# A change to a kernel

A Trainium2 kernel in raw Bass. Each change is traced through the code before it is run; then its result is given, and at the end why.

## The inputs

From the reference program:

~~~python
kernel_name = 'mk_seq_postln_d1_jaxref_r4_94fb8f'
~~~

The reference program's inputs, by name, type and shape:

~~~text
L0_attn_x: float32 [4, 1024, 256]
L0_attn_W_attn: float32 [768, 256]
L0_attn_b_attn: float32 [768]
L0_attn_W_proj: float32 [256, 256]
L0_attn_b_proj: float32 [256]
L0_attn_rel_emb: float32 [32, 16]
L0_ffn_gate_w: float32 [2, 256]
L0_ffn_w1: float32 [2, 256, 1024]
L0_ffn_b1: float32 [2, 1024]
L0_ffn_w2: float32 [2, 1024, 256]
L0_ffn_b2: float32 [2, 256]
L0_ffn_sw1: float32 [256, 1024]
L0_ffn_sb1: float32 [1024]
L0_ffn_sw2: float32 [1024, 256]
L0_ffn_sb2: float32 [256]
~~~

## The kernel

This version passes the check below. Parts that the changes do not touch are left out, as marked.

~~~python
from contextlib import ExitStack
import numpy as np
import concourse.bass as bass
from concourse import mybir
F32 = mybir.dt.float32
F32R = mybir.dt.float32r
I32 = mybir.dt.int32
BF16 = mybir.dt.bfloat16
ALU = mybir.AluOpType
ACT = mybir.ActivationFunctionType
AX = mybir.AxisListType
P = 128
B, T, C = 4, 1024, 256
H, D = 16, 16
HID = 1024
E = 2
KC = C // P
TT = 512
NB = TT // P
TILES = B * T // TT
TPB = T // TT
HC = HID // P
UH = 4
UNITS = H // UH
KB = T // P
BUCKETS = 32
WIN = 2 * P
NPART = 2
STACK = 3 * D
GUARD = 2
KROWS = STACK + GUARD
ROWS_H = 64
EPS = 1e-5
ROW = C + 8
# ... lines 35 to 51 left out
def output_pieces():
    summed, out = set(), []
    for s, blocks in enumerate(STEPS):
        pieces = []
        for half, j, q, w, col in blocks:
            at = q
            while at < q + w:
# ... lines 59 to 64 left out
                at = end
# ... lines 66 to 83 left out
def bucket_rows():
# ... lines 85 to 90 left out
    rows = np.zeros((BUCKETS, 3 * P), np.float32)
# ... lines 92 to 94 left out
def build(nc, x, w_attn, b_attn, w_proj, b_proj, rel_emb, gate_w, w1, b1, w2, b2, sw1, sb1, sw2, sb2,
          buckets, out):
    with ExitStack() as ctx:
        def sb(name, shape, dt=F32):
            return ctx.enter_context(nc.sbuf_tensor(name, shape, dt))
        def dram(name, shape, dt):
            return nc.dram_tensor(name, shape, dt, kind="Internal").ap()
        x_tiles = x.rearrange("b t c -> (b t) c").rearrange("(n k p) c -> p n k c", k=NB, p=P)
# ... lines 103 to 105 left out
        ident = sb("ident", [P, P])
        y_at = region(nc, ctx, "y_all", KC * B * T * 4)
        y_t = overlay(nc, "y_t", [P, KC, B * T], F32, y_at)
        wp_hi = sb("wp_hi", [P, KC, C], F32R)
        wp_lo = sb("wp_lo", [P, KC, C], F32R)
        bp_row = sb("bp_row", [P, C])
        slots = ctx.enter_context(nc.psum_tensor("slots", [P, SLOTS, 2, TT], F32))
        o_ps = ctx.enter_context(nc.psum_tensor("o_ps", [P, 2, TT], F32))
# ... lines 114 to 116 left out
        TILE_BYTES = NB * ROW * 4
        work_at = region(nc, ctx, "work", 8 * TILE_BYTES)
        shared_at = region(nc, ctx, "shared", 8 * NB * C * 4)
        v_all = overlay(nc, "v_all", [P, B * KB, C], F32, work_at)
# ... lines 121 to 127 stand in the diff
        shared_raw = overlay(nc, "shared_raw", [P, 2, KC * HID], F32, shared_at + 4 * NB * C * 4)
        with ExitStack() as held:
            bias_t = held.enter_context(nc.sbuf_tensor("bias_t", [P, H, WIN], F32))
            wide = held.enter_context(nc.sbuf_tensor("wide", [1, 1], I32))
            neg_guard = held.enter_context(nc.sbuf_tensor("neg_guard", [P, 1], F32))
            guard_fill = held.enter_context(nc.sbuf_tensor("guard_fill", [P, GUARD, P], F32R))
            k_st = held.enter_context(nc.sbuf_tensor("k_st", [P, 2, UH // 2, T], F32R))
            q_first = held.enter_context(nc.sbuf_tensor("q_first", [P, UH // 2, T], F32R))
            q_second = held.enter_context(nc.sbuf_tensor("q_second", [P, UH // 2, T], F32R))
            v_st = held.enter_context(nc.sbuf_tensor("v_st", [P, UNITS, KB, UH, 2 * D], F32))
            st_ld = [ctx.enter_context(nc.semaphore(f"st_ld{i}")) for i in range(2)]
# ... lines 139 to 178 left out
class Ready:
    def __init__(self, nc, keep):
        def sem(name):
            return keep.enter_context(nc.semaphore(name))
# ... lines 183 to 191 left out
        self.shared_low = sem("shared_low_ready")
# ... lines 193 to 195 left out
def load_parts(sp, q_rows, k_rows, first, k_st, q_st, loaded):
    for side in range(2):
        at = ROWS_H * side
        heads = slice(first + side, first + side + UH - 1, 2)
        sp.dma_start(k_st[at:at + 2 * D].bitcast(F32), k_rows[0:2 * D, heads]).then_inc(loaded, 16)
        sp.dma_start(k_st[at + 2 * D:at + 3 * D].bitcast(F32), k_rows[0:D, heads]).then_inc(loaded, 16)
        sp.dma_start(q_st[at:at + D].bitcast(F32), q_rows[0:D, heads]).then_inc(loaded, 16)
        sp.dma_start(q_st[at + D:at + 3 * D].bitcast(F32), q_rows[0:2 * D, heads]).then_inc(loaded, 16)
def unit_rows(qk_d, b, g):
    rows = qk_d.rearrange("b c n (d h) t -> b c (n d) h t", d=D)
# ... lines 206 to 208 left out
def load_guard(sp, guard_d, b, g, q_st, loaded):
    rows = guard_d[bass.ds(b, 1)].rearrange("o g h t -> (o g) h t")
    for side in range(2):
        at = ROWS_H * side + STACK
        heads = slice(UH * g + side, UH * g + side + UH - 1, 2)
        sp.dma_start(q_st[at:at + GUARD].bitcast(F32), rows[:, heads]).then_inc(loaded, 16)
def region(nc, ctx, name, size):
    at = -(-nc.sbuf_base // 32) * 32
    ctx.enter_context(nc.sbuf_tensor(name, [P, size // 4], F32))
# ... lines 218 to 220 left out
PRODUCTS = [(0, 0), (0, 1), (1, 0)]
# ... lines 222 to 230 left out
def project_in(nc, keep, ready, slots, o_ps, ident, wp_hi, wp_lo, bp_row, v_all, shared_at, y_at, bias_t, wide, neg_guard, guard_fill, qk_d, guard_d, pad_row, rs_at,
               k_st, v_st, q_first, q_second, st_ld, x_tiles, w_attn, b_attn, w_proj, b_proj, rel_emb, buckets):
    HG = H // KC
    with ExitStack() as ctx:
        def sb(name, shape, dt=F32):
            return ctx.enter_context(nc.sbuf_tensor(name, shape, dt))
        def sem(name):
            return keep.enter_context(nc.semaphore(name))
# ... lines 239 to 247 left out
        xt = [sb("xt_hi", [P, TPB, KC, TT], F32R), overlay(nc, "xt_lo", [P, TPB, KC, TT], F32R, rs_at)]
        NC = 2 * KC
        parts = overlay(nc, "parts", [P, 2, NC, NPART, TT], F32R, y_at)
# ... lines 251 to 511 left out
        def tensor(pe):
            def turn(n, t):
                pe.wait_ge(x_ld[t], 16 * (n // TPB + 1) if isinstance(n, int) else 16 * (turn.b + 1))
                if not (isinstance(n, int) and n == 0):
                    pe.wait_ge(xt_l, n)
                if not (isinstance(n, int) and n <= 1):
                    pe.wait_ge(normed, 2 * (n - 1))
                for kc in range(KC):
                    for k in range(NB):
                        ins = pe.transpose(slots[:, 0, kc, P * k:P * k + P], x_in[:, t, k, P * kc:P * kc + P], ident[:, :])
                ins.then_inc(xt_ps, 1)
# ... lines 523 to 605 left out
def exact_maxima(nc, keep, ready, slots, o_ps, ident, bias_t, wide, qk_d, guard_d, q_first, q_second, st_ld, shared_at):
    HG = H // KC
    STEPS_C = HG * KB
    PARTS_DMAS = 8
    with ExitStack() as ctx:
        def sb(name, shape, dt=F32):
            return ctx.enter_context(nc.sbuf_tensor(name, shape, dt))
        def sem(name):
            return keep.enter_context(nc.semaphore(name))
# ... lines 615 to 623 left out
        def sync(sp):
            rows = qk_d.rearrange("b c n (d h) t -> b c (n d) h t", h=HG)
# ... lines 626 to 648 left out
        def vector(dve):
            dve.wait_ge(ready.wide, 1)
            with dve.If(dve.value_load(wide[:, :], min_val=0, max_val=1) != 0):
# ... lines 652 to 659 left out
                with dve.Fori(0, B) as b:
                    with dve.Fori(0, KC) as c:
                        for h in range(HG):
                            for qb in range(KB):
# ... lines 664 to 671 left out
                                dve.tensor_tensor(row[:, first:first + width], row[:, first:first + width],
                                                  bias_q[:, bass.ds(c * HG + h, 1), WIN - width:WIN].rearrange("p o x -> p (o x)"),
                                                  ALU.add).then_inc(added, 1)
# ... lines 675 to 678 left out
                    dve.tensor_scalar(neg[:, :], o_ps[:, 0, 0:P], -1.0, None, ALU.mult).then_inc(neg_ok, 1)
# ... lines 680 to 683 left out
                    dve.tensor_tensor(neg_parts[:, 1], neg[:, :], neg_parts[:, 0].bitcast(F32), ALU.subtract).then_inc(split, 1)
                dve.wait_ge(neg_out, 16 * GUARD * (B + 1))
            dve.sem_inc(ready.decided, 1)
        def tensor(pe):
            pe.wait_ge(ready.wide, 1)
            with pe.If(pe.value_load(wide[:, :], min_val=0, max_val=1) != 0):
# ... lines 690 to 703 left out
                with pe.Fori(0, B) as b:
                    with pe.Fori(0, KC) as c:
                        for h in range(HG):
                            if h % UH == 0:
                                pe.wait_ge(all_ld, 16 * PARTS_DMAS * (2 * (KC * b + c) + h // UH + 1))
                            for qb in range(KB):
                                k = KB * h + qb
                                pe.wait_ge(maxed, STEPS_C * (KC * b + c) + k + 1)
                                for a in range(qb // NB + 1):
                                    w = min(P * (qb + 1) - TT * a, TT)
                                    at = ROWS_H * (h % 2)
# ... lines 715 to 721 left out
                    pe.transpose(o_ps[:, 0, 0:P], most[:, :], ident[:, :]).then_inc(most_ps, 1)
# ... lines 723 to 725 left out
def attend(nc, keep, ready, slots, o_ps, v_all, bias_t, neg_guard, y_t, qk_d, guard_d, k_st, v_st, q_st, st_ld, shared_at,
           shared_w, shared_raw, sw1, sw2, tile, divide, rs_row, xs_d, base_d, pad_row):
    with ExitStack() as ctx:
        def sb(name, shape, dt=F32):
            return ctx.enter_context(nc.sbuf_tensor(name, shape, dt))
        def sem(name):
            return keep.enter_context(nc.semaphore(name))
        probs = sb("probs", [P, PBUFS, 2, TT])
        o_sb = overlay(nc, "o_sb", [P, UNITS, T], F32, shared_at)
        sums, rsums = divide.sums, divide.rsums
# ... lines 736 to 742 stand in the diff
        SB = SU * UNITS
        NEAR_U = len(NEAR_STEPS) * PAIRS
        HG = H // KC
        EVAC1, EVAC0, INVERT = (1, 1), (NSTEP - 1, 1), (0, 1)
        y_out, rs_in, y_norm = divide.y_out, divide.rs_in, divide.y_norm
# ... lines 748 to 750 left out
        def fetch_sums(sp, b):
            sp.wait_ge(rs_out, 16 * (b + 1))
            sp.wait_ge(y_norm, b + 1)
# ... lines 754 to 758 left out
        def sync(sp):
# ... lines 760 to 769 left out
            def move_unit(b, g):
                dst = sp.snap(b * T) if not isinstance(b, int) else b * T
                sp.wait_ge(o_ev, 2 * (UNITS * b + g + 1))
                for j in range(UH):
# ... lines 774 to 785 stand in the diff
                             src.rearrange("(k p) c -> p k c", p=P)).then_inc(sw_ld, 16)
            sp.wait_ge(ready.norms, TILES)
            for t in range(TPB):
# ... lines 789 to 797 stand in the diff
                load_stacks(b, 3)
                if before:
                    fetch_sums(sp, b - 1)
                move_unit(b, 1)
                if after:
                    load_stacks(b + 1, 0)
                if 1 <= b <= 2:
                    load_shared(b - 1)
                move_unit(b, 2)
# ... lines 807 to 818 stand in the diff
        def gpsimd(pool):
            def load_v(b, g):
                src = v_all[:, bass.ds(KB * b, KB), UH * D * g:UH * D * (g + 1)]
                pool.tensor_copy(v_st[:, g, :, :, 0:D], src.rearrange("p k (h d) -> p k h d", d=D)).then_inc(v_in, 1)
            pool.sem_inc(y_norm, 1)
            pool.wait_ge(ready.v, TPB)
# ... lines 825 to 827 left out
            for g in range(1, UNITS):
                load_v(0, g)
            pool.wait_ge(ready.v, TILES)
            def body(b, before, after):
# ... lines 832 to 837 stand in the diff
                    if after:
# ... lines 839 to 850 stand in the diff
                for g in range(UNITS):
                    for s in range(NSTEP):
                        w = sum(x_[3] for x_ in STEPS[s])
                        for pair in range(PAIRS):
                            k = SU * g + PAIRS * s + pair
                            if s in NEAR_STEPS:
                                act.wait_ge(biased, NEAR_U * (UNITS * b + g) + PAIRS * NEAR_STEPS.index(s) + pair + 1)
# ... lines 858 to 862 left out
                            if before or g >= AP_UNITS:
                                nc.scalar.activation(dst, src, ACT.Exp).then_inc(exped, 1)
                            else:
# ... lines 866 to 878 stand in the diff
                if half == 0 and not (isinstance(b, int) and b == 0):
                    dve.wait_ge(y_out[g], 16 * UH * b)
                    dve.wait_ge(sum_in, 16 * UH * b)
# ... lines 882 to 892 stand in the diff
                if (s, pair) == EVAC1:
                    if g >= 1:
                        evacuate(b, g - 1, 1)
                    elif before:
                        evacuate(b - 1, UNITS - 1, 1)
# ... lines 898 to 901 left out
            def body(b, before, after):
                for g in range(UNITS):
                    for s in range(NSTEP):
                        if s in NEAR_STEPS:
                            for pair in range(PAIRS):
# ... lines 907 to 909 left out
                                for col, w, first in near(STEPS[s]):
                                    tile = slots[:, k % SLOTS, :, col:col + w]
                                    ins = dve.tensor_tensor(tile, tile, bias_t[:, h0:h0 + 2, first:first + w], ALU.add)
                                ins.then_inc(biased, 1)
                                between(b, g, s, pair, before, after)
                        else:
                            for pair in range(PAIRS):
# ... lines 917 to 928 stand in the diff
                buf = g % 2
                k = PAIRS * i + pair
                if s == 0 and pair == 0:
# ... lines 932 to 937 left out
                for half, j, q, w, col in STEPS[s]:
                    q0 = TT * half + q
                    for h in range(2):
                        at = ROWS_H * h
# ... lines 942 to 945 left out
            def outputs(b, i, before):
# ... lines 947 to 949 left out
                if s == 0:
                    if i == 0 and not before:
                        pe.wait_ge(ones_ok, 3)
                    pe.wait_ge(v_in, UNITS * b + g + 1)
                pe.wait_ge(exped, SB * b + k + PAIRS)
                for i2, (half, j, q, w, col, first, last) in enumerate(pieces):
                    if first and (before or g):
                        pe.wait_ge(o_ev, 2 * (UNITS * b + g) + half - 1)
# ... lines 958 to 968 left out
            def ahead(b, i, pair, before, after):
                n = UNITS * NSTEP
                if i < n:
                    scores(b, i, pair, not before)
                elif after:
                    scores(b + 1, i - n, pair, False)
            def body(b, before, after):
                for i in range(UNITS * NSTEP):
                    for pair in range(PAIRS):
                        ahead(b, i + 2, pair, before, after)
# ... lines 979 to 985 stand in the diff
        return stage
M = 1 + E
NQ = M * HC
class Division:
    pass
def division(nc, ctx, y_t, rs_row):
    step = Division()
    step.y_out = [ctx.enter_context(nc.semaphore(f"y_out{g}")) for g in range(UNITS)]
    step.sums = ctx.enter_context(nc.sbuf_tensor("sums", [UH * UNITS * KB, P], F32))
    step.rsums = ctx.enter_context(nc.sbuf_tensor("rsums", [UH * UNITS * KB, P], F32))
    step.rs_in = ctx.enter_context(nc.semaphore("rs_in"))
    step.y_norm = ctx.enter_context(nc.semaphore("y_norm"))
    RS_DMAS = 2 * UH
    def batch(pool, b):
        pool.wait_ge(step.rs_in, 16 * RS_DMAS * (b + 1))
        for g in range(UNITS):
            pool.wait_ge(step.y_out[g], 16 * UH * (b + 1))
        y = y_t[:, :, bass.ds(b * T, T)]
        pool.tensor_tensor(y, y, rs_row[:, :, :], ALU.mult).then_inc(step.y_norm, 1)
    step.batch = batch
# ... lines 1006 to 1012 stand in the diff
        return ctx.enter_context(nc.semaphore(name))
    def place(name, i, shape, dt):
        return overlay(nc, name, shape, dt, work_at + TILE_BYTES * i)
    x_sb = [place("x_sb0", 0, [P, NB, C], F32)[:, :, :], sb("x_sb1", [P, NB, C])[:, :, :]]
    x1 = [place(f"x1_{i}", 1 + i, [P, NB, ROW], F32) for i in range(2)]
    base = place("base", 3, [P, NB, C], F32)[:, :, :]
    yh, yl, xt_hi, xt_lo = (place(name, 4 + i, [P, KC, TT], F32R)[:, :, :]
                            for i, name in enumerate(("yh", "yl", "x1t_hi", "x1t_lo")))
# ... lines 1021 to 1024 left out
    b1_c = sb("b1_c", [P, M, HC])
    eps_c = sb("eps_c", [P, 1])
    stats = sb("stats", [P, NB, 6]); mv = sb("mv", [P, NB, 2]); sd = sb("sd", [P, NB]); rstd = sb("rstd", [P, NB])
    two_banks = slots[:, 1]
    ld_b1 = sem("ld_b1")
# ... lines 1030 to 1036 stand in the diff
        for i in range(M):
            pool.dma_start(b1_c[:, i, :], b1_d[i].rearrange("(k p) -> p k", p=P),
                         allow_slow_non_contiguous=True).then_inc(ld_b1, 16)
    def load_x(sp, t):
        if t >= 2:
            sp.wait_ge(r_ok, t - 1)
        sp.dma_start(x_sb[t % 2], x_tiles[:, t]).then_inc(x_ld2[t % 2], 16)
# ... lines 1044 to 1054 stand in the diff
            act.wait_ge(divide.y_norm, B + 1)
# ... lines 1056 to 1085 stand in the diff
        dve.wait_ge(rstd_ok, t + 1)
        r = x1[t % 2][:, :, 0:C]
        for k in range(NB):
            dve.tensor_scalar(r[:, k], r[:, k], mv[:, k, 0:1], rstd[:, k:k + 1], ALU.subtract, ALU.mult
# ... lines 1090 to 1111 stand in the diff
    steps.x1 = x1
    steps.base = base
    steps.y2 = y2
    steps.o_out = o_out
    steps.xs_sb = xs_sb
    steps.bs_sb = bs_sb
    steps.b1_c = b1_c
    steps.ld_b1 = ld_b1
    steps.load_b1 = load_b1
    steps.first_high_y = first_high_y
    steps.xt_hi = xt_hi
    steps.xt_lo = xt_lo
    steps.eps_c = eps_c
    steps.x_tiles = x_tiles
    steps.yh_ok = yh_ok
    steps.yl_ok = yl_ok
    steps.proj_ps = proj_ps
    steps.r_ok = r_ok
    steps.x1_ok = x1_ok
    steps.xt_ps2 = xt_ps2
    steps.xl_ok = xl_ok
    steps.l1_ps = l1_ps
    steps.xs_done = xs_done
    steps.acc_ok = acc_ok
    steps.load_x = load_x
    steps.residual = residual
    steps.low_y = low_y
    steps.high_y = high_y
    steps.root1 = root1
    steps.high_x1 = high_x1
    steps.norm1 = norm1
    steps.norm1_end = norm1_end
# ... lines 1144 to 1149 stand in the diff
    def sb(name, shape, dt=F32):
        return ctx.enter_context(nc.sbuf_tensor(name, shape, dt))
    def sem(name):
        return ctx.enter_context(nc.semaphore(name))
    x1, base, xt_hi, xt_lo = tile.x1, tile.base, tile.xt_hi, tile.xt_lo
    xs_sb, bs_sb = tile.xs_sb, tile.bs_sb
    r_ok, x1_ok, xl_ok, xt_ps2 = tile.r_ok, tile.x1_ok, tile.xl_ok, tile.xt_ps2
    l1_ps, eps_c, b1_c, xs_done, acc_ok = tile.l1_ps, tile.eps_c, tile.b1_c, tile.xs_done, tile.acc_ok
# ... lines 1158 to 1208 left out
    LAST_T = TILES - 1
# ... lines 1210 to 1222 left out
    PROJ_AT, LN1_AT, PLACE_AT = 1, 2, 4
# ... lines 1224 to 1231 left out
    def blocks(u):
        return NB if u < LAST_U else NB // 2
    def cols(t):
        return slice(NB * t, NB * t + NB)
    def sync_start(sp):
        sp.wait_ge(ready.outputs, NSTEP * PAIRS * UNITS * B)
# ... lines 1238 to 1242 left out
    def sync(sp):
# ... lines 1244 to 1280 left out
        sp.wait_ge(tile.yl_ok, TILES)
# ... lines 1282 to 1284 left out
        sp.wait_ge(tile.proj_ps, TILES)
# ... lines 1286 to 1292 left out
        for j in range(EXP_TILES - 2):
# ... lines 1294 to 1296 left out
            sp.wait_ge(l1_ps, HC * (FIRST + j + 1))
            load_weights(j + 2)
            sp.wait_ge(acc_ok, NB * (FIRST + j + 1))
# ... lines 1300 to 1306 stand in the diff
        pool.affine_select(out=before_m[:, :], in_=every_m[:, :], compare_op=ALU.is_gt, fill=0.0, base=0,
                           pattern=[[1, P]], channel_multiplier=-1).then_inc(made, 1)
        pool.iota(token_id[:, :], pattern=[[P, TILES * NB]], base=0, channel_multiplier=1,
                  allow_small_or_imprecise_dtypes=True).then_inc(made, 1)
        pool.iota(tile_start[:, :], pattern=[[TT, TILES]], base=TT // 2, channel_multiplier=0,
                  allow_small_or_imprecise_dtypes=True).then_inc(made, 1)
        for i in range(2):
            pool.memset(x1[i][:, :, C + 1:ROW], 0.0).then_inc(made, 1)
        def scatter(rows, src, t, done):
            for k in range(NB):
                pool.indirect_dma_start(rows[:, :], bass.IndirectOffsetOnAxis(slot_i[:, t % 2, k:k + 1], 0),
# ... lines 1318 to 1353 left out
        for j in range(EXP_TILES):
            if j < 2:
                e = expert[j]
            else:
                e = pool.value_load(expert_i[0:1, j:j + 1], min_val=0, max_val=1)
                pool.wait_ge(hf_ok, HC * (FIRST + j - 1))
# ... lines 1360 to 1366 left out
            pool.tensor_tensor(bs_sb[j % 2][:, 0:nk, :], bs_sb[j % 2][:, 0:nk, :],
                               other_row[:, bass.ds(e, 1), :].to_broadcast([P, nk, C]), ALU.add).then_inc(bs_ok, 1)
# ... lines 1369 to 1371 left out
    def scalar(act):
        act.wait_ge(tile.ld_b1, 16 * M)
        def root2(j):
            act.wait_ge(mv2_ok, NB * (j + 1))
            nc.scalar.activation(sd2[:, :], mv2[:, :, 1], ACT.Sqrt, bias=eps_c[:, 0:1]).then_inc(sd2_ok, 1)
# ... lines 1377 to 1383 stand in the diff
            for q in range(HC):
                n = HC * u + q
                bias = b1_c[:, 0, q:q + 1] if u < FIRST else b1_cur[:, (u - FIRST) % 2, q:q + 1]
# ... lines 1387 to 1389 left out
                w = P * blocks(u)
# ... lines 1391 to 1394 left out
                nc.scalar.activation(h_hi[:, n % 3, 0:w], h_f[:, q % 2, 0:w], ACT.Copy).then_inc(hh_ok, 1)
# ... lines 1396 to 1405 left out
            for n in pieces_after(u):
                act.wait_ge(w_ld[n], 16)
                nc.scalar.activation(piece(n, experts_w[0]), piece(n, experts_raw), ACT.Copy).then_inc(w_hi_ok, 1)
        for k in range(blocks(LAST_U)):
            root2_last(k)
    def vector(dve):
        def gate(t, e):
            if t == 0:
                dve.wait_ge(ld_gate, 16 * E)
            dve.wait_ge(x1_ok, NB * (t + 1))
# ... lines 1416 to 1421 left out
        def count(t):
            dve.wait_ge(score_ok, E * NB * (t + 1))
            dve.tensor_tensor(picked[:, cols(t)], score[:, 1], score[:, 0], ALU.is_gt).then_inc(m_ok, 1)
# ... lines 1425 to 1431 left out
            dve.tensor_copy(x1[t % 2][:, :, C], token_id[:, cols(t)]).then_inc(id_col, 1)
            if t:
                dve.wait_ge(slot_ok, t)
            dve.tensor_tensor(lead[:, :], picked[:, cols(t)], from_end[:, cols(t)], ALU.mult).then_inc(lead_ok, 1)
            for k in range(NB):
                n = NB * t + k
                dve.wait_ge(seen_ok, n + 1)
                dve.tensor_tensor(seen[:, n + 1:n + 2], seen[:, n:n + 1], picked[:, n:n + 1], ALU.add).then_inc(seen_ok, 1)
            dve.wait_ge(lead_ok, 2 * t + 1)
            dve.tensor_tensor(lead[:, :], lead[:, :], token_id[:, cols(t)], ALU.add).then_inc(lead_ok, 1)
        def place(t):
# ... lines 1443 to 1446 left out
            dve.tensor_tensor(slot_i[:, t % 2, :], lead[:, :], place_bank, ALU.subtract).then_inc(slot_ok, 1)
            if t == LAST_T:
# ... lines 1449 to 1455 left out
                dve.tensor_reduce(full[:, 0:1], second[:, 0:TILES], AX.X, ALU.add).then_inc(first_ok, 1)
# ... lines 1457 to 1464 left out
                dve.tensor_scalar(row_f[:, 0:TILES], row_f[:, 0:TILES], -float(TT // 2), None, ALU.add).then_inc(first_ok, 1)
# ... lines 1466 to 1470 left out
        def other_constants():
            dve.wait_ge(ld_row, 16 * M)
            dve.tensor_tensor(base0[:, :], b2_r[:, 0], b2_r[:, 1], ALU.add).then_inc(sum_ok, 1)
            dve.wait_ge(sum_ok, 1)
            dve.tensor_tensor(base0[:, :], base0[:, :], b2_r[:, 2], ALU.add).then_inc(sum_ok, 1)
        def add_part(n):
# ... lines 1477 to 1481 left out
            for i in range(NB):
# ... lines 1483 to 1486 left out
                else:
                    dve.wait_ge(part_ok, HC * e + q)
                    dve.scalar_tensor_tensor(other_row[:, e], chunk, r, other_row[:, e], ALU.mult, ALU.add).then_inc(part_ok, 1)
# ... lines 1490 to 1507 left out
        def norm2(j):
# ... lines 1509 to 1512 left out
            for k in range(NB):
                dve.bn_aggr(mv2[:, k], stats2[:, k]).then_inc(mv2_ok, 1)
# ... lines 1515 to 1523 left out
        def finish():
            j = EXP_TILES - 1
            def sums(k):
                dve.wait_ge(last_ps, k + 1)
                dve.tensor_tensor(y2[:, k], acc_bank[k], bs_sb[j % 2][:, k], ALU.add).then_inc(acc_ok, 1)
                dve.wait_ge(acc_ok, NB * (FIRST + j) + k + 1)
                dve.bn_stats(stats2[:, k], y2[:, k]).then_inc(st2_ok, 1)
                dve.wait_ge(st2_ok, NB * j + k + 1)
                dve.bn_aggr(mv2[:, k], stats2[:, k]).then_inc(mv2_ok, 1)
# ... lines 1533 to 1544 left out
        for u in range(LAST_U + 1):
            for q in range(HC):
# ... lines 1547 to 1567 left out
                if u and q == LN1_AT:
                    for p_ in pieces_after(u - 1):
                        dve.wait_ge(w_hi_ok, p_ + 1)
                        dve.tensor_tensor(piece(p_, experts_w[1]), piece(p_, experts_raw),
                                          piece(p_, experts_w[0]).bitcast(F32), ALU.subtract).then_inc(w_lo_ok, 1)
# ... lines 1573 to 1592 left out
    def tensor(pe):
        def constants():
            pe.wait_ge(one_ok, 1)
            pe.wait_ge(part_ok, E * HC)
            pe.wait_ge(r_ok, CONST_U + 2)
# ... lines 1598 to 1600 left out
        def find_places(t):
# ... lines 1602 to 1604 left out
            pe.wait_ge(xl_ok, t + 1)
            if t < LAST_T:
                pe.wait_ge(r_ok, t + 2)
# ... lines 1608 to 1612 left out
        def turn_rows(j):
            pe.wait_ge(xs_ld[j % 2], 16 * (j // 2 + 1))
            pe.wait_ge(xl_ok, FIRST + j)
            if j == 0:
                pe.wait_ge(route_ok, 2)
            for kc in range(KC):
                for k in range(blocks(FIRST + j)):
                    ins = pe.transpose(slots[:, 1, kc, P * k:P * k + P], xs_sb[j % 2][:, k, P * kc:P * kc + P],
                                       ident[:, :])
            ins.then_inc(xt_ps2, 1)
# ... lines 1623 to 1629 stand in the diff
                    pe.wait_ge(cur_ld[(u - FIRST) % 2], 32 * ((u - FIRST) // 2 + 1))
# ... lines 1631 to 1636 stand in the diff
                                    start=(i == 0 and kc == 0), stop=(i == 2 and kc == KC - 1))
            ins.then_inc(l1_ps, 1)
        def output(u, q, e):
            n = HC * u + q
# ... lines 1641 to 1646 stand in the diff
                for i, (a, w) in enumerate(PRODUCTS):
                    ins = pe.matmul(acc_bank[k], (h_hi, h_lo)[a][:, n % 3, P * k:P * k + P],
                                    w2_chunk(u, w, q, e),
                                    start=(q == 0 and i == 0), stop=(q == HC - 1 and i == 2))
                if u == LAST_U and q == HC - 1:
                    ins.then_inc(last_ps, 1)
            if not (u == LAST_U and q == HC - 1):
                ins.then_inc(l2_done, 1)
        e = None
        for u in range(LAST_U + 1):
            if u >= FIRST:
                e = pe.value_load(expert_i[0:1, u - FIRST:u - FIRST + 1], min_val=0, max_val=1)
            if u == LAST_T:
                find_places(u)
            hidden(u, 0)
            hidden(u, 1)
# ... lines 1663 to 1669 stand in the diff
                    find_places(u)
                if u == CONST_U and q == CONST_AT:
                    pe.wait_ge(slot_ok, u + 1)
                    constants()
                if q == turn_at(u):
# ... lines 1675 to 1678 left out
                    if u < LAST_T:
# ... lines 1680 to 1686 left out
def token(t):
    return bass.ds(t * TT, TT)
# ... lines 1689 to 1706 left out
~~~

## The check

Each version is built for the chip and then run in the instruction-level simulator with its race detector on. The run must end, and the outputs must be finite and agree with the reference within bounds. A version can fail by a data race, a semaphore race, a deadlock, NaN or inf, wrong values, a read of memory that it has not written, or a refusal by the build. The simulator fills memory that was never written with NaN and refuses most reads of bytes that still belong to an earlier tile.

## Change 1, to the kernel above

~~~diff
--- before.py
+++ after.py
@@ -121,7 +121,7 @@
         rs_row = ctx.enter_context(nc.sbuf_tensor("rs_row", [P, KC, T], F32, side="right"))
         rs_at = nc.sbuf_top
         divide = division(nc, ctx, y_t, rs_row)
-        tile = tile_steps(nc, ctx, slots, ident, y_t, wp_hi, wp_lo, bp_row, work_at, TILE_BYTES, x_tiles,
+        tile = tile_steps(nc, ctx, slots, o_ps, ident, y_t, wp_hi, wp_lo, bp_row, work_at, TILE_BYTES, x_tiles,
                           [sb1] + [b1[e] for e in range(E)], divide)
         shared_w = (overlay(nc, "shared_hi", [P, 2, KC * HID], F32R, shared_at),
                     overlay(nc, "shared_lo", [P, 2, KC * HID], F32R, shared_at + 4 * NB * C * 4))
@@ -736,7 +736,7 @@
         rsum_d = nc.dram_tensor("rsum_d", [UH, UNITS, T], F32, kind="Internal").ap()
         ones_ok = ready.ones; v_in = sem("v_in")
         s_ps = sem("s_ps"); biased = sem("biased"); exped = sem("exped"); pv_read = ready.outputs; o_ev = sem("o_ev")
-        sum_in = sem("sum_in")
+        sum_in = sem("sum_in"); sum_first = sem("sum_first")
         rsum_ok = sem("rsum_ok"); rs_out = sem("rs_out")
         sw_ld = sem("sw_ld"); sw_high = sem("sw_high"); sw_low = ready.shared_low
         SU = NSTEP * PAIRS
@@ -774,12 +774,13 @@
                     base = D * (UH * (g % 2) + j)
                     sp.dma_start(y_t[base:base + D, g // 2, bass.ds(dst, T)], o_sb[32 * j:32 * j + D, g, :]
                                  ).then_inc(y_out[g], 16)
-            def move_sums(b):
-                sp.wait_ge(o_ev, 2 * UNITS * (b + 1))
+            def move_sums(b, units, landed):
+                sp.wait_ge(o_ev, 2 * (UNITS * b + units.stop))
                 for j in range(UH):
-                    sp.dma_start(sums[UNITS * KB * j:UNITS * KB * (j + 1), :],
-                                 o_sb[32 * j + D:32 * j + D + 1].rearrange("o g (k q) -> o (g k) q", q=P)
-                                 ).then_inc(sum_in, 16)
+                    at = UNITS * KB * j
+                    sp.dma_start(sums[at + KB * units.start:at + KB * units.stop, :],
+                                 o_sb[32 * j + D:32 * j + D + 1, units].rearrange("o g (k q) -> o (g k) q", q=P)
+                                 ).then_inc(landed, 16)
             def load_shared(i):
                 src = (sw1, sw2)[i]
                 sp.dma_start(shared_raw[:, i].rearrange("p (k c) -> p k c", c=src.shape[1]),
@@ -789,9 +790,13 @@
                 sp.wait_ge(ready.stored[t], 16 * 2 * KC * B)
             def body(b, before, after):
                 if before:
-                    move_sums(b - 1)
+                    move_sums(b - 1, slice(0, UNITS), sum_in)
                     move_unit(b - 1, UNITS - 1)
                 load_stacks(b, 2)
+                if not after:
+                    sp.wait_ge(v_in, UNITS * B)
+                    tile.load_x(sp, 0)
+                    tile.load_x(sp, 1)
                 if before:
                     spread_sums(sp, b - 1)
                 move_unit(b, 0)
@@ -807,12 +812,10 @@
                 if after:
                     load_stacks(b + 1, 1)
                 else:
-                    sp.wait_ge(v_in, UNITS * B)
-                    tile.load_x(sp, 0)
-                    tile.load_x(sp, 1)
+                    move_sums(b, slice(0, UNITS - 1), sum_first)
             batches(sp, B - 1, body)
-            move_sums(B - 1)
             move_unit(B - 1, UNITS - 1)
+            move_sums(B - 1, slice(UNITS - 1, UNITS), sum_in)
         def sync_end(sp):
             spread_sums(sp, B - 1)
             fetch_sums(sp, B - 1)
@@ -832,6 +835,13 @@
                 if before:
                     pool.wait_ge(pv_read, SB * b)
                     load_v(b, UNITS - 1)
+                if not after:
+                    pool.wait_ge(v_in, UNITS * B)
+                    pool.wait_ge(y_norm, 2)
+                    for t in range(TPB):
+                        tile.first_high_y(pool, t)
+                        tile.low_y(pool, t)
+                        tile.residual(pool, t)
                 for g in range(1, UNITS):
                     if g == UNITS - 1 and before:
                         divide.batch(pool, b - 1)
@@ -839,12 +849,17 @@
                         pool.wait_ge(pv_read, SB * b + SU * g)
                         load_v(b + 1, g - 1)
             batches(pool, B - 1, body)
-            pool.wait_ge(v_in, UNITS * B)
-            pool.wait_ge(y_norm, 2)
-            tile.first_high_y(pool)
-            tile.residual(pool, 0)
-            tile.low_y(pool, 0)
-            tile.residual(pool, 1)
+            def split_shared(n, i, cols):
+                pool.tensor_copy(shared_w[0][:, i, cols], shared_raw[:, i, cols]).then_inc(sw_high, 1)
+                pool.wait_ge(sw_high, n)
+                pool.tensor_tensor(shared_w[1][:, i, cols], shared_raw[:, i, cols], shared_w[0][:, i, cols].bitcast(F32), ALU.subtract
+                                   ).then_inc(sw_low, 1)
+            pool.wait_ge(sw_ld, 32)
+            pool.wait_ge(sum_first, 16 * UH)
+            for g in range(UNITS - 1):
+                pool.wait_ge(y_out[g], 16 * UH * B)
+            split_shared(1, 0, slice(0, KC * HID))
+            split_shared(2, 1, slice(0, T))
         def scalar(act):
             act.wait_ge(ready.guard, 1)
             def body(b, before, after):
@@ -866,13 +881,11 @@
                                 nc.scalar.activation(dst, src, ACT.Exp, bias=neg_guard[:, 0:1]).then_inc(exped, 1)
             batches(act, B - 1, body)
             tile.root1(act, 0)
+            tile.high_x1(act, 0, NB)
             act.wait_ge(sw_ld, 32)
-            for g in range(UNITS):
-                act.wait_ge(y_out[g], 16 * UH * B)
+            act.wait_ge(y_out[UNITS - 1], 16 * UH * B)
             act.wait_ge(sum_in, 16 * UH * B)
-            nc.scalar.activation(shared_w[0][:, 0], shared_raw[:, 0], ACT.Copy).then_inc(sw_high, 1)
-            tile.high_x1(act, 0, NB)
-            nc.scalar.activation(shared_w[0][:, 1], shared_raw[:, 1], ACT.Copy).then_inc(sw_high, 1)
+            nc.scalar.activation(shared_w[0][:, 1, T:], shared_raw[:, 1, T:], ACT.Copy).then_inc(sw_high, 1)
         def vector(dve):
             def evacuate(b, g, half):
                 dve.wait_ge(pv_read, SB * b + SU * g + PAIRS * HALF_END[half])
@@ -882,11 +895,13 @@
                 dve.tensor_copy(o_sb[:, g, TT * half:TT * half + TT], o_ps[:, half]).then_inc(o_ev, 1)
             def invert(b):
                 dve.wait_ge(sum_in, 16 * UH * (b + 1))
+                if b == B - 1:
+                    dve.wait_ge(sum_first, 16 * UH)
                 dve.wait_ge(y_norm, b + 1)
                 dve.reciprocal(rsums[:, :], sums[:, :]).then_inc(rsum_ok, 1)
-            def shared_low(i):
-                dve.wait_ge(sw_high, i + 1)
-                dve.tensor_tensor(shared_w[1][:, i], shared_raw[:, i], shared_w[0][:, i].bitcast(F32), ALU.subtract
+            def second_low():
+                dve.wait_ge(sw_high, 3)
+                dve.tensor_tensor(shared_w[1][:, 1, T:], shared_raw[:, 1, T:], shared_w[0][:, 1, T:].bitcast(F32), ALU.subtract
                                   ).then_inc(sw_low, 1)
             dve.wait_ge(ready.bias, 1)
             def between(b, g, s, pair, before, after):
@@ -917,12 +932,13 @@
                                 between(b, g, s, pair, before, after)
             batches(dve, B - 1, body)
             evacuate(B - 1, UNITS - 1, 1)
-            tile.norm1(dve, 0)
+            for side in range(2):
+                tile.first_sum(dve, side)
+            tile.norm1_end(dve, 0)
+            tile.second_sum(dve)
+            tile.low_x1(dve, 0, NB)
+            second_low()
             invert(B - 1)
-            tile.norm1_end(dve, 0)
-            shared_low(0)
-            tile.low_x1(dve, 0, NB)
-            shared_low(1)
         def tensor(pe):
             def scores(b, i, pair, first):
                 g, s = i // NSTEP, i % NSTEP
@@ -979,7 +995,9 @@
                     outputs(b, i, before)
             batches(pe, B - 1, body)
             pe.wait_ge(exped, SB * B)
-            tile.project(pe, 0)
+            tile.project_first(pe)
+            pe.wait_ge(o_ev, 2 * UNITS * B)
+            tile.project_second(pe)
             tile.turn(pe, 0)
         stage = Stage(sync, gpsimd, scalar, vector, tensor)
         stage.sync_end = sync_end
@@ -1006,7 +1024,7 @@
     return step
 class TileSteps:
     pass
-def tile_steps(nc, ctx, slots, ident, y_t, wp_hi, wp_lo, bp_row, work_at, TILE_BYTES, x_tiles, b1_d, divide):
+def tile_steps(nc, ctx, slots, o_ps, ident, y_t, wp_hi, wp_lo, bp_row, work_at, TILE_BYTES, x_tiles, b1_d, divide):
     def sb(name, shape, dt=F32):
         return ctx.enter_context(nc.sbuf_tensor(name, shape, dt))
     def sem(name):
@@ -1030,7 +1048,7 @@
     x_ld2 = [sem("x_ld20"), sem("x_ld21")]; yh_ok = sem("yh_ok"); yl_ok = sem("yl_ok"); xb_ok = sem("xb_ok"); proj_ps = sem("proj_ps")
     r_ok = sem("r_ok"); st_ok = sem("st_ok"); mv_ok = sem("mv_ok"); sd_ok = sem("sd_ok"); rstd_ok = sem("rstd_ok")
     x1_ok = sem("x1_ok"); xt_ps2 = sem("xt_ps2"); xh_ok = sem("xh_ok"); xl_ok = sem("xl_ok")
-    eps_ok = sem("eps_ok")
+    eps_ok = sem("eps_ok"); half_ps = sem("half_ps"); half_r = sem("half_r"); xh_half = sem("xh_half")
     l1_ps = sem("l1_ps")
     xs_done = [sem("xs_done0"), sem("xs_done1")]; acc_ok = sem("acc_ok")
     def load_b1(pool):
@@ -1044,11 +1062,14 @@
     def residual(pool, t):
         pool.wait_ge(x_ld2[t % 2], 16 * (t // 2 + 1))
         pool.tensor_tensor(x_sb[t % 2], x_sb[t % 2], bp_row[:, :].unsqueeze(1).to_broadcast([P, NB, C]), ALU.add).then_inc(xb_ok, 1)
-    def first_high_y(pool):
-        pool.tensor_copy(yh, y_t[:, :, 0:TT]).then_inc(yh_ok, 1)
+    def y_parts(t):
+        return (xt_hi, xt_lo) if t == 1 else (yh, yl)
+    def first_high_y(pool, t):
+        pool.tensor_copy(y_parts(t)[0], y_t[:, :, token(t)]).then_inc(yh_ok, 1)
     def low_y(eng, t):
+        hi, lo = y_parts(t)
         eng.wait_ge(yh_ok, t + 1)
-        eng.tensor_tensor(yl, y_t[:, :, token(t)], yh.bitcast(F32), ALU.subtract).then_inc(yl_ok, 1)
+        eng.tensor_tensor(lo, y_t[:, :, token(t)], hi.bitcast(F32), ALU.subtract).then_inc(yl_ok, 1)
     def high_y(act, t):
         act.wait_ge(proj_ps, t)
         if t * TT == (B - 1) * T:
@@ -1056,30 +1077,51 @@
         nc.scalar.activation(yh, y_t[:, :, token(t)], ACT.Copy).then_inc(yh_ok, 1)
     def root1(act, t):
         act.wait_ge(mv_ok, NB * (t + 1))
+        act.wait_ge(eps_ok, 1)
         nc.scalar.activation(sd[:, :], mv[:, :, 1], ACT.Sqrt, bias=eps_c[:, 0:1]).then_inc(sd_ok, 1)
     def high_x1(act, u, blocks):
         act.wait_ge(xt_ps2, u + 1)
         if u:
             act.wait_ge(l1_ps, HC * u)
+        if u == 0:
+            act.wait_ge(proj_ps, 2)
+            nc.scalar.activation(xt_hi[:, 0], two_banks[:, 0], ACT.Copy).then_inc(xh_half, 1)
+            nc.scalar.activation(xt_hi[:, 1], two_banks[:, 1], ACT.Copy).then_inc(xh_ok, 1)
+            return
         w = P * blocks
         nc.scalar.activation(xt_hi[:, :, 0:w], two_banks[:, :, 0:w], ACT.Copy).then_inc(xh_ok, 1)
+    def moments(dve, t, blocks):
+        for k in blocks:
+            dve.bn_stats(stats[:, k], x1[t % 2][:, k, 0:C]).then_inc(st_ok, 1)
+        dve.wait_ge(st_ok, NB * t + blocks[-1] + 1)
+        for k in blocks:
+            dve.bn_aggr(mv[:, k], stats[:, k]).then_inc(mv_ok, 1)
+    def first_sum(dve, side):
+        blocks = range(NB // 2 * side, NB // 2 * side + NB // 2)
+        rows = slice(blocks.start, blocks.stop)
+        if side == 0:
+            dve.memset(eps_c[:, :], EPS).then_inc(eps_ok, 1)
+            dve.wait_ge(xb_ok, 1)
+        dve.wait_ge(proj_ps if side else half_ps, 1)
+        dve.tensor_tensor(x1[0][:, rows, 0:C], slots[:, 1, side].rearrange("p (k c) -> p k c", c=C), x_sb[0][:, rows], ALU.add
+                          ).then_inc(r_ok if side else half_r, 1)
+        dve.wait_ge(r_ok if side else half_r, 1)
+        moments(dve, 0, blocks)
+    def second_sum(dve):
+        dve.wait_ge(proj_ps, 2)
+        dve.wait_ge(xb_ok, 2)
+        dve.tensor_tensor(x1[1][:, :, 0:C], o_ps[:, :].rearrange("p a (k c) -> p (a k) c", c=C), x_sb[1], ALU.add
+                          ).then_inc(r_ok, 1)
     def norm1(dve, t):
-        if t == 0:
-            dve.memset(eps_c[:, :], EPS).then_inc(eps_ok, 1)
-            dve.wait_ge(eps_ok, 1)
-        dve.wait_ge(proj_ps, t + 1)
-        dve.wait_ge(xb_ok, t + 1)
         if t >= 2:
+            dve.wait_ge(proj_ps, t + 1)
+            dve.wait_ge(xb_ok, t + 1)
             dve.wait_ge(xs_done[t % 2], 16 * NB * (t // 2))
             dve.wait_ge(acc_ok, NB * (t - 1))
-        r = x1[t % 2][:, :, 0:C]
-        dve.tensor_tensor(r, two_banks.rearrange("p a (k c) -> p (a k) c", c=C), x_sb[t % 2], ALU.add).then_inc(r_ok, 1)
+            dve.tensor_tensor(x1[t % 2][:, :, 0:C], two_banks.rearrange("p a (k c) -> p (a k) c", c=C), x_sb[t % 2], ALU.add
+                              ).then_inc(r_ok, 1)
         dve.wait_ge(r_ok, t + 1)
-        for k in range(NB):
-            dve.bn_stats(stats[:, k], r[:, k]).then_inc(st_ok, 1)
-        dve.wait_ge(st_ok, NB * (t + 1))
-        for k in range(NB):
-            dve.bn_aggr(mv[:, k], stats[:, k]).then_inc(mv_ok, 1)
+        moments(dve, t, range(NB))
     def norm1_end(dve, t):
         dve.wait_ge(sd_ok, t + 1)
         dve.reciprocal(rstd[:, :], sd[:, :]).then_inc(rstd_ok, 1)
@@ -1090,22 +1132,38 @@
                               ).then_inc(x1_ok, 1)
     def low_x1(dve, u, blocks):
         w = P * blocks
+        if u == 0:
+            dve.wait_ge(xh_half, 1)
+            dve.tensor_tensor(xt_lo[:, 0], two_banks[:, 0], xt_hi[:, 0].bitcast(F32), ALU.subtract)
+            dve.wait_ge(xh_ok, 1)
+            dve.tensor_tensor(xt_lo[:, 1], two_banks[:, 1], xt_hi[:, 1].bitcast(F32), ALU.subtract).then_inc(xl_ok, 1)
+            return
         dve.wait_ge(xh_ok, u + 1)
         dve.tensor_tensor(xt_lo[:, :, 0:w], two_banks[:, :, 0:w], xt_hi[:, :, 0:w].bitcast(F32), ALU.subtract
                           ).then_inc(xl_ok, 1)
+    def project_blocks(pe, t, blocks, banks):
+        parts = y_parts(t)
+        for k in blocks:
+            for i, (a, w) in enumerate(PRODUCTS):
+                for kc in range(KC):
+                    ins = pe.matmul(banks[:, k // 2, C * (k % 2):C * (k % 2) + C],
+                                    parts[a][:, kc, P * k:P * k + P], (wp_hi, wp_lo)[w][:, kc, :],
+                                    start=(i == 0 and kc == 0), stop=(i == 2 and kc == KC - 1))
+        return ins
     def project(pe, t):
         pe.wait_ge(yl_ok, t + 1)
+        project_blocks(pe, t, range(NB), slots[:, 1]).then_inc(proj_ps, 1)
+    def project_first(pe):
+        pe.wait_ge(yl_ok, 1)
+        project_blocks(pe, 0, range(NB // 2), slots[:, 1]).then_inc(half_ps, 1)
+        project_blocks(pe, 0, range(NB // 2, NB), slots[:, 1]).then_inc(proj_ps, 1)
+    def project_second(pe):
+        pe.wait_ge(yl_ok, 2)
+        project_blocks(pe, 1, range(NB), o_ps).then_inc(proj_ps, 1)
+    def turn(pe, t):
         for k in range(NB):
-            for i, (a, w) in enumerate(PRODUCTS):
-                for kc in range(KC):
-                    ins = pe.matmul(slots[:, 1, k // 2, C * (k % 2):C * (k % 2) + C],
-                                    (yh, yl)[a][:, kc, P * k:P * k + P], (wp_hi, wp_lo)[w][:, kc, :],
-                                    start=(i == 0 and kc == 0), stop=(i == 2 and kc == KC - 1))
-        ins.then_inc(proj_ps, 1)
-    def turn(pe, t):
-        pe.wait_ge(x1_ok, NB * (t + 1))
-        for kc in range(KC):
-            for k in range(NB):
+            pe.wait_ge(x1_ok, NB * t + k + 1)
+            for kc in range(KC):
                 ins = pe.transpose(slots[:, 1, kc, P * k:P * k + P], x1[t % 2][:, k, P * kc:P * kc + P], ident[:, :])
         ins.then_inc(xt_ps2, 1)
     steps = TileSteps()
@@ -1144,6 +1202,11 @@
     steps.low_x1 = low_x1
     steps.project = project
     steps.turn = turn
+    steps.first_sum = first_sum
+    steps.second_sum = second_sum
+    steps.project_first = project_first
+    steps.project_second = project_second
+    steps.xh_ok = xh_ok
     return steps
 def feed_forward(nc, ctx, ready, slots, o_ps, ident, shared_w, shared_raw, shared_at, y_at, xs_d, base_d, pad_row, out_rows, gate_w,
                  w1, w2, b2s, tile, divide):
@@ -1300,7 +1363,6 @@
             load_base(j + 2)
         sp.wait_ge(out_done, 16 * (NB * TILES + blocks(LAST_U)))
     def gpsimd(pool):
-        tile.low_y(pool, 1)
         pool.wait_ge(ready.outputs, NSTEP * PAIRS * UNITS * B)
         pool.memset(every_m[:, :], 1.0).then_inc(made, 1)
         pool.wait_ge(made, 1)
@@ -1377,7 +1439,6 @@
         def root2_last(k):
             act.wait_ge(mv2_ok, NB * (EXP_TILES - 1) + k + 1)
             nc.scalar.activation(sd2[:, k:k + 1], mv2[:, k, 1:2], ACT.Sqrt, bias=eps_c[:, 0:1]).then_inc(sd2_ok, 1)
-        tile.high_y(act, 1)
         for u in range(LAST_U + 1):
             if u >= FIRST:
                 act.wait_ge(b1_ok, u - FIRST + 1)
@@ -1623,7 +1684,7 @@
         def hidden(u, q):
             n = HC * u + q
             if q == 0:
-                pe.wait_ge(xl_ok, u + 1)
+                pe.wait_ge(tile.xh_ok, u + 1)
                 if u == 0:
                     pe.wait_ge(ready.shared_low, 1)
                 if u >= FIRST:
@@ -1631,6 +1692,8 @@
             if n >= 2:
                 pe.wait_ge(hf_ok, n - 1)
             for i, (a, w) in enumerate(PRODUCTS):
+                if q == 0 and a:
+                    pe.wait_ge(xl_ok, u + 1)
                 for kc in range(KC):
                     ins = pe.matmul(l1_bank[q % 2][:, 0:P * blocks(u)], w1_of(u, w)[:, kc, P * q:P * q + P],
                                     (xt_hi, xt_lo)[a][:, kc, 0:P * blocks(u)],
@@ -1641,6 +1704,9 @@
             pe.wait_ge(hl_ok, n + 1)
             if n == 0:
                 pe.wait_ge(ready.shared_low, 2)
+                pe.wait_ge(r_ok, 2)
+            if n == HC // 2:
+                pe.wait_ge(ready.shared_low, 3)
             for k in range(blocks(u)):
                 if q == 0 and u:
                     pe.wait_ge(acc_ok, NB * (u - 1) + k + 1)
@@ -1663,7 +1729,7 @@
             for q in range(HC):
                 if q + 2 < HC:
                     hidden(u, q + 2)
-                if u < LAST_T and q == PROJ_AT:
+                if 0 < u < LAST_T and q == PROJ_AT:
                     pe.wait_ge(xl_ok, u + 1)
                     tile.project(pe, u + 1)
                 if u < LAST_T and q == PLACE_AT:
~~~

### Trace

1. The hunks in order.
 - build, `tile_steps`: gains `o_ps`.
 - attend semaphores: new `sum_first`.
 - `move_sums(b, units, landed)`: a range of units, its own semaphore; rows of `sums`, row 32j+16 of `o_sb`.
 - sync body: `load_x` for tiles 0 and 1 moves earlier; last batch moves sums of units 0-2 on `sum_first`, unit 3 on `sum_in`.
 - gpsimd: y splits and residuals move into the last body; new `split_shared`, incrementing `sw_high` and `sw_low`.
 - scalar: `high_x1` earlier; one copy left, `shared_w[0][:, 1, T:]`, incrementing `sw_high`.
 - vector: `first_sum`, `second_sum`, `second_low` (waits `sw_high` 3, increments `sw_low`), `invert` last.
 - tensor: `project_first` into `slots[:, 1]`, `project_second` into `o_ps`.
 - tile steps: new `half_ps`, `half_r`, `xh_half`; tile 1's y parts live in `xt_hi`/`xt_lo`; `turn` waits per block.
 - feed_forward: `low_y(1)`, `high_y(1)` removed; `hidden` waits `xh_ok`, then `xl_ok`; `output` waits `r_ok` 2 and `shared_low` 3; project skipped at u = 0.

2. Early use of the work region. `v_all` takes 4*8*256*4 = 32768 bytes at `work_at`; TILE_BYTES is 4*264*4 = 4224, so `xt_hi` (index 6, byte 25344) and `xt_lo` (29568) lie over late V blocks. Do the Pool writes come too soon? `pool.wait_ge(v_in, UNITS * B)` waits for 16. Pool issues four loads for batch 0, three for each next batch and unit 3 at the start of each later body; 16 is reached just after `load_v(3, 3)`, which precedes the wait. Sync's `load_x(0)` has the same wait. Closed by `v_in` 16.

3. Does that sync wait hang? Sync has already passed `move_sums(2, ...)`, which needed `o_ev` 24, hence PE finished batch 2; Pool's `pool.wait_ge(pv_read, SB * b)` is therefore met. Pool then waits for `x_ld2`, which sync issues next without needing Pool's later `divide.batch`. No cycle shows in the printed waits.

4. Y parts. `y_norm` starts at 1 and batch 0 makes it 2, in Pool's body 1. `first_high_y(0)`, `low_y(0)` give `yh_ok` 1 and `yl_ok` 1; tile 1 gives 2 and 2. Then ACT's `high_y(act, 2)` waits `proj_ps` 2, which follows `yl_ok` 2 through PE, so its increment of `yh_ok` cannot meet Pool's wait for 2. A semaphore with two incrementing engines is thus ordered here.

5. Projections and banks. `project_first` comes after `exped` SB*B, so the score slots are read out. Blocks 0,1 fill `slots[:, 1, 0]`, blocks 2,3 `slots[:, 1, 1]`; DVE's `first_sum(0)` reads the first bank after `half_ps` while PE writes the second. The Trainium skill's PSUM page makes collisions a matter of bank and quadrant, so these are apart. `project_second` waits `o_ev` 32, all evacuations. `output` at n == 0 waits `r_ok` 2, which is `second_sum`'s read of `o_ps`. `proj_ps` is 1, 2, then 3 from `project(2)` at u = 1.

6. Norm and turn. `st_ok` waits are 2 and 4, then 8 for tile 1; `mv_ok` 4 releases `root1`, whose `eps_ok` 1 is set by the memset. `r_ok` 1 comes after side 0 was waited through `half_r`, so `load_x(2)` is safe. `turn(0)` waits `x1_ok` k+1; the first such increment follows both bank reads on DVE. `high_x1(0)` overwrites `xt_hi` after `proj_ps` 2, hence after `project_second` read it. In `low_x1(0)` the first subtract has no increment; the skill states that the VectorE queue is strict FIFO, and the second subtract carries `xl_ok`, whose operands are disjoint from the first's.

7. Sums. The first part waits `o_ev` 2*(12+3) = 30, writes rows 32j to 32j+23, and adds 64 to `sum_first`. The second waits 32, writes rows 32j+24 to 32j+31, and brings `sum_in` from 192 to 256. `invert(3)` waits for both. Evacuations of batch 3 wait only for 192. Closed.

8. Shared weights, bytes. `o_sb` and `shared_hi` both start at `shared_at`, 16384 bytes; units 0,1 lie under `[:, 0]`, unit 2 under `[:, 1, 0:T]`, unit 3 under `[:, 1, T:]`. Pool waits `sum_first` 64 and `y_out[0..2]` 256; ACT waits `y_out[3]` 256 and `sum_in` 256. Each writes only bytes whose moves have landed. The regions are right.

9. Shared weights, counts. Three instructions increment `sw_high`: Pool's copy of part 0, Pool's copy of part 1's first half, ACT's copy of its second half. Pool does `tensor_copy(...).then_inc(sw_high, 1)` and then `pool.wait_ge(sw_high, n)` with n = 1. Can ACT's increment meet that wait? ACT needs `root1(0)`, `high_x1(0)`, `sw_ld` 32, `y_out[3]` and `sum_in`. Among these, `proj_ps` 2 needs Pool's y parts, which come before `split_shared`. None needs Pool's copy of the shared weights. Conversely, nothing in Pool's split holds ACT back. So `sw_high` = 1 may come from ACT while Pool's copy of 2048 columns is still in flight, and the subtract reads `shared_w[0][:, 0]` too early. n = 2 has the same fault: Pool's first plus ACT's. Pool program order does not make the earlier copy complete: the skill's GPSIMD page calls consecutive Pool instructions no barrier between cores, and the wait was put there to order them.

10. `sw_low` too. Pool's two subtracts and DVE's `second_low` increment it; PE waits for 1, 2 and 3. `second_low` waits `sw_high` 3, so Pool's second copy is done, but not Pool's second subtract. Value 2 can be Pool's first subtract plus DVE's, and PE's `pe.wait_ge(ready.shared_low, 2)` passes with `shared_lo[:, 1, 0:T]` unfinished. At 3 all three are in. DVE's own wait for 3 on `sw_high` is exact.

11. Does timing hide it? Pool may usually run earlier, since units 0-2 land before unit 3, though its two 2048-column passes are long. The check has a race detector, and the order between ACT's increment and Pool's waits is absent on every schedule in the printed lines. The old form had one engine per semaphore (ACT for `sw_high`, DVE for `sw_low`).

12. Ranking. Legality and space show nothing wrong: Pool touches only SBUF, and each DVE op has at most one PSUM input. The fault is the shared counters `sw_high` and `sw_low`, met first at `pool.wait_ge(sw_high, 1)`. It should surface as a semaphore race; a data race on `shared_hi`/`shared_lo` is the same fault seen from the memory side and ranks second.

Verdict before the run: it fails with a semaphore race (chance of passing: 10 in 100).

### Result

The version failed with a semaphore race.

~~~text
SemaphoreRace: Activation (I-2996) increments semaphore 204:sw_high from 2 to 3 and is not ordered after Pool (I-1308)'s wait for it >= 1, which can be met by Pool (I-1306) (incremented it to 1) and also by this update: on hardware the wait may pass after either.
~~~

## Trying a fix

Step 9 found this fault: Activation I-2996, the copy of `shared_w[0][:, 1, T:]`, raises `sw_high` from 2 to 3, while Pool I-1308 waits for the 1 of Pool I-1306. ACT's increment must follow both Pool increments. Step 10's twin on `sw_low` needs DVE's increment after both Pool subtracts.

~~~diff
--- before.py
+++ after.py
@@ -886,4 +886,5 @@
             act.wait_ge(y_out[UNITS - 1], 16 * UH * B)
             act.wait_ge(sum_in, 16 * UH * B)
+            act.wait_ge(sw_high, 2)
             nc.scalar.activation(shared_w[0][:, 1, T:], shared_raw[:, 1, T:], ACT.Copy).then_inc(sw_high, 1)
         def vector(dve):
@@ -902,4 +903,5 @@
             def second_low():
                 dve.wait_ge(sw_high, 3)
+                dve.wait_ge(sw_low, 2)
                 dve.tensor_tensor(shared_w[1][:, 1, T:], shared_raw[:, 1, T:], shared_w[0][:, 1, T:].bitcast(F32), ALU.subtract
                                   ).then_inc(sw_low, 1)
~~~

ACT's increment now follows both Pool increments of `sw_high`, and DVE's follows both of `sw_low`, so waits for 1 and 2 count Pool alone and 3 stays exact. Pool's split needs sync's moves and loads, whose evacuations DVE has already issued, so no cycle appears. No semaphore or space is added. The remaining risk is a second fault that this race hid, in left-out lines such as waits on `ready.shared_low` or the bank assignments. Chance of passing: 77 in 100.

The patched version passed the check.

The pass bears out the cause and shows neither a cycle nor a further fault in the simulator; the patched version was not run on a chip. The patch cures the fault with two added waits, giving up the overlap of ACT's copy with Pool's two copies and of DVE's subtract with Pool's second subtract. No run tested either wait alone. The risk named in left-out lines was a guess, and no fault came of it.

## Why change 1 failed

The rule: an increment that a `>=` wait did not count is safe if it is ordered after that wait, or after every increment the wait counted. The message applies it. Before the change, ACT alone raised `sw_high` and DVE alone raised `sw_low`, so each count told whose work was done.

At the reported wait, chip damage is not settled: copy and subtract cover the same partitions from the same start, and the Trainium skill's GPSIMD page states its hazard for partitions that a different core wrote. The missing order on `sw_low` could harm a chip, because PE could read part of `shared_w[1][:, 1, 0:T]` unfinished.

The trace in hindsight. The verdict was right, and step 9 decided it. Its support is false in one place: "calls consecutive Pool instructions no barrier between cores" does not carry "reads `shared_w[0][:, 0]` too early", because both instructions span the same 128 partitions and each core reads what it wrote itself. The recounted values hold: 16 for `v_in`, 64, 192 and 256 for the sums, 16384 bytes. Step 10's second fault on `sw_low` follows from the code, though no message named it; in the patched version DVE's own wait for `sw_low` 2 closes it. The pass found no fault in what steps 2 to 8 cleared, for the simulator only. Step 11's "Pool may usually run earlier" was a guess; ACT's step from 2 to 3 agrees with it.

To carry over. When work counted on one semaphore is divided between engines, check for every wait below the final count whether the other engine's increment is ordered after that wait, or after every increment that the wait counts; if it is neither, the count may no longer tell whose work is done.
